# A change to a kernel

A Trainium2 kernel in raw Bass. Each change is traced through the code before it is run; then its result is given, and at the end why.

## The inputs

From the reference program:

~~~python
kernel_name = 'mk_conv_preact_d1_conv_nchw256_r2_aa4662'
_drawn_inputs = setup_inputs
def setup_inputs(seed: int=0):
    np.random.seed(seed)
    _w = jnp.asarray
    def _rec_inputs():
        import jax
        import jax.numpy as jnp
        _gk = jax.random.key(seed)
        x = -8.268e-05 + 0.9999 * jax.random.normal(jax.random.fold_in(_gk, 1), (32, 128, 56, 56), jnp.float32)
        return x
    x = _rec_inputs()
    def _L0_conv_setup():
        import jax, jax.numpy as jnp
        import numpy as np
        EPS = 0.0001
        def _zca_forward(x, weight, bias, groups=16):
            N, C, H, W = x.shape
            G = groups
            c = C // G
            M = N * H * W
            xf = jnp.transpose(x, (1, 0, 2, 3)).reshape(C, M)
            mu = jnp.mean(xf, axis=1, keepdims=True)
            xc = xf - mu
            xg = xc.reshape(G, c, M)
            cov = jnp.einsum('gim,gjm->gij', xg, xg) / M
            cov = cov + EPS * jnp.eye(c, dtype=x.dtype)
            e, v = jnp.linalg.eigh(cov)
            inv_sqrt = jax.lax.rsqrt(e)
            proj = jnp.einsum('gik,gk,gjk->gij', v, inv_sqrt, v)
            xw = jnp.einsum('gij,gjm->gim', proj, xg).reshape(C, M)
            out = xw * weight + bias
            return jnp.transpose(out.reshape(C, N, H, W), (1, 0, 2, 3))
        key = jax.random.key(seed)
        k1, k2 = jax.random.split(key)
        N, C, H, W = (32, 128, 56, 56)
        x = jax.random.normal(k1, (N, C, H, W), dtype=jnp.float32)
        weight = jax.random.uniform(k2, (C, 1), dtype=jnp.float32)
        bias = jnp.zeros((C, 1), dtype=jnp.float32)
        return {'x': x, 'weight': weight, 'bias': bias}
    _L0_conv_all = _L0_conv_setup()
    _L0_conv_in = {k: v for k, v in _L0_conv_all.items() if k in ('weight', 'bias')}
    del _L0_conv_all
    return {'x': x, 'L0_conv_weight': _L0_conv_in['weight'], 'L0_conv_bias': _L0_conv_in['bias']}
def setup_inputs(seed=0):
    import zlib
    import numpy as np
    out = dict(_drawn_inputs(seed))
    spreads = {'L0_conv_bias': (0.0, 0.1)}
    factors = {}
    for name, (base, spread) in spreads.items():
        noise = np.random.default_rng([zlib.crc32(name.encode()), seed]).standard_normal(out[name].shape)
        drawn = base * np.exp(spread * noise) if base else spread * noise
        out[name] = jnp.asarray(drawn.astype(out[name].dtype))
    for name, factor in factors.items():
        out[name] = (out[name] * factor).astype(out[name].dtype)
    return out
~~~

## The kernel

This version passes the check below. Lines that stand in the diff are not repeated here, as marked.

~~~python
from contextlib import ExitStack
import numpy as np
import concourse.bass as bass
from concourse import mybir
ALU = mybir.AluOpType
ACT = mybir.ActivationFunctionType
AX = mybir.AxisListType
F32 = mybir.dt.float32
F16 = mybir.dt.float16
P = 128
N, C, HW = 32, 128, 56 * 56
CG = 8
GROUPS = C // CG
GN = 4
TILES = N * CG // P
SAMPLES = N // TILES
RING = 3
GN_EPS, ZCA_EPS = 1e-5, 1e-4
Y_SCALE = 256.0
TRACE = 8.002
BN = 448
BN_CHUNKS = HW // BN
SPLIT = 784
SPLITS = TILES * HW // SPLIT
LOW = 392
LOWS = TILES * HW // LOW
APPLY = 448
APPLY_CHUNKS = TILES * HW // APPLY
REST = HW % P
QUADS = TILES * (HW // (4 * P)) + 1
QT = HW // (4 * P)
HALF_SLOTS = 28
POLY = [(5.140391, -5.1224), (2.54983, -0.6431659), (2.47836, -0.6337678), (2.319821, -0.6127667),
        (2.036406, -0.5746435), (1.707804, -0.5293551), (1.528766, -0.5040983), (1.500535, -0.5000757)]
ITERS = len(POLY)
HOP_MU, HOP_COV = 0, 1
HOP_M = [None] + [2 * k + 1 for k in range(1, ITERS)]
HOP_YUZ = [2 * k + 2 for k in range(ITERS)]
HOP_T = 2 * ITERS + 1
# ... lines 40 to 53 stand in the diff
for _name, _w in (("ident", P), ("avg", P), ("bmask", P), ("ones", P), ("gmask", 64), ("sel", CG),
                  ("e16", 2 * CG), ("expand", P), ("eps", CG), ("eye2", 2 * CG), ("eye15", CG),
                  ("ai", 2 * CG * ITERS)):
    COLS[_name] = (_at, _at + _w)
    _at += _w
CONST_COLS = _at
def constants():
    k = np.zeros((P, CONST_COLS), np.float32)
    p = np.arange(P)
    def put(name, a):
        lo, hi = COLS[name]
        k[:a.shape[0], lo:hi] = a
    put("ident", np.eye(P))
    put("avg", (p[:, None] // GN == p[None] // GN) / GN)
    put("bmask", p[:, None] // CG == p[None] // CG)
    put("ones", np.ones((P, P)))
    ch, part = p // 2, p % 2
# ... lines 71 to 77 stand in the diff
    put("eps", eye * (ZCA_EPS / TRACE))
    put("eye2", np.concatenate([eye, eye], 1))
    put("eye15", 1.5 * eye)
    put("ai", np.concatenate([eye * a for a, b in POLY for _ in range(2)], 1))
    return k
def zca_residual(nc: bass.Bass, x: bass.AP, weight: bass.AP, bias: bass.AP, const: bass.AP, out: bass.AP):
    with ExitStack() as ctx:
        def sb(name, shape, dt=F32):
            return ctx.enter_context(nc.sbuf_tensor(name, shape, dt))
        def ps(name, shape, dt=F32):
            return ctx.enter_context(nc.psum_tensor(name, shape, dt))
        def sem(name):
            return ctx.enter_context(nc.semaphore(name))
        x_ring = sb("x_ring", [P, RING, TILES, HW])
        hl_ring = sb("hl_ring", [P, RING, TILES, HW, 2], F16)
        out_buf = sb("out_buf", [P, TILES, HW])
        hl_t = sb("hl_t", [P, 3, 4 * P, 2], F16)
        cst = sb("cst", [P, CONST_COLS])
        wb8 = sb("wb8", [CG, 2, GROUPS])
        wb = sb("wb", [P, GROUPS, 3])
        wb_g = sb("wb_g", [P, 3])
        bn = sb("bn", [P, TILES, BN_CHUNKS, 6])
        mv = sb("mv", [P, RING, TILES, 2])
        dev = sb("dev", [P, RING, TILES])
        var = sb("var", [P, TILES])
# ... lines 103 to 113 stand in the diff
        mu = sb("mu", [P, 2 * CG])
        g_masked = sb("g_masked", [P, 64])
        g_red = sb("g_red", [P, CG])
        cov = sb("cov", [CG, CG])
        pp = sb("pp", [CG, 2 * CG])
        yuz = sb("yuz", [CG, 3 * CG])
        tz = sb("tz", [CG, CG])
        res = sb("res", [CG, CG])
        zx = sb("zx", [CG, P])
        rmu = sb("rmu", [P, CG])
        pmu = sb("pmu", [P, 1])
        shift = sb("shift", [P, 1])
        pb = sb("pb", [P, P])
        rw = sb("rw", [P, TILES])
        a_mat = sb("a_mat", [P, TILES, P])
        a_hi = sb("a_hi", [P, RING, TILES, P], F16)
        a_lo = sb("a_lo", [P, RING, TILES, P], F16)
        fin_mul = sb("fin_mul", [P, RING, TILES])
        fin_add = sb("fin_add", [P, RING, TILES])
        ps_apply = ps("ps_apply", [P, 3, 512])
        ps_turn = ps("ps_turn", [P, 2, 512])
        ps_gram = ps("ps_gram", [P, 512])
        ps_small = ps("ps_small", [P, 512])
        ps_stat = ps("ps_stat", [P, 512])
        x_landed = [[sem(f"x_landed_{r}_{s}") for s in range(TILES)] for r in range(RING)]
        out_stored = [sem(f"out_stored_{s}") for s in range(TILES)]
        const_landed = sem("const_landed")
        wb_product = sem("wb_product")
        wb_ready = sem("wb_ready")
        bn_done = sem("bn_done")
        stat_step = sem("stat_step")
        stat_mm = sem("stat_mm")
        root_done = sem("root_done")
        y_ready = sem("y_ready")
        h_ready = sem("h_ready")
        l_ready = sem("l_ready")
        turned = sem("turned")
        turn_copied = sem("turn_copied")
        gram_done = sem("gram_done")
        gram_masked = sem("gram_masked")
        gram_reduced = sem("gram_reduced")
        solve_mm = sem("solve_mm")
        solve_read = sem("solve_read")
        cov_copied = sem("cov_copied")
        res_copied = sem("res_copied")
        tail_step = sem("tail_step")
        a_hi_ready = sem("a_hi_ready")
# ... lines 161 to 167 stand in the diff
        out_dram = out.rearrange("(s n) (g c) h w -> g s n c (h w)", s=TILES, c=CG)
        def k_(name, rows=P):
            lo, hi = COLS[name]
            return cst[0:rows, lo:hi]
        ai = k_("ai", CG)
        s_mu = ps_small[:, 0:16]
        s_cov = ps_small[0:CG, 16:24]
        s_mm = ps_small[0:CG, 24:40]
        s_yuz = ps_small[0:CG, 56:80]
        s_t = ps_small[0:CG, 80:88]
        s_v = ps_small[0:CG, 88:96]
        s_zx = ps_small[0:CG, 96:224]
        s_root = ps_small[:, 224:232]
        s_mean = ps_stat[:, 0:2]
        s_var = ps_stat[:, 2:4]
        s_turn = ps_small[:, 256:512]
        s_wb = ps_small[:, 128:160]
        def wait_apart(eng, semaphore, value):
            eng.wait_ge(semaphore, value)
            eng.sem_inc(passed, 1)
        def ring_of(g, slot, c):
            return (APPLY_CHUNKS * slot + c) % 3
        def in_step(lo, i, hi=GROUPS):
            return not isinstance(i, int) or lo <= i < hi
        def pipeline(eng, step, first, loop_lo, loop_hi, last):
            for i in range(first, loop_lo):
                step(i, i % RING, (i + 1) // RING)
            with eng.Fori(0, (loop_hi - loop_lo) // RING) as trip:
                for u in range(RING):
                    step(trip * RING + (loop_lo + u), (loop_lo + u) % RING, trip + (loop_lo + u + 1) // RING)
            for i in range(loop_hi, last + 1):
                step(i, i % RING, (i + 1) // RING)
        FULL_LO, FULL_HI = 3, 3 + RING * 4
        LAST = GROUPS + 1
        assert FULL_HI + 1 <= GROUPS
        block = ctx.enter_context(nc.Block())
        @block.sync
        def _(sp):
            def load(g, slot, s):
                sp.dma_start(x_ring[:, slot, s, :], x_dram[g, s]).then_inc(x_landed[slot][s], 16)
            for s in range(TILES):
                load(0, 0, s)
            sp.dma_start(cst[:], const).then_inc(const_landed, 16)
            with nc.allow_non_contiguous_dma(reason="256 channel scalars, once"):
                sp.dma_start(wb8[:, 0, :], weight.rearrange("(g j) o -> j (g o)", j=CG)).then_inc(const_landed, 16)
                sp.dma_start(wb8[:, 1, :], bias.rearrange("(g j) o -> j (g o)", j=CG)).then_inc(const_landed, 16)
            for g in range(1, RING):
                for s in range(TILES):
                    load(g, g, s)
            def step(i, slot, visit):
                for s in range(TILES):
                    if in_step(0, i, GROUPS - RING):
                        sp.wait_ge(l_ready, LOWS * i + LOWS // TILES * (s + 1))
                        load(i + RING, slot, s)
                    if in_step(2, i, GROUPS + 2):
                        sp.wait_ge(out_ready, APPLY_CHUNKS * (i - 2) + APPLY_CHUNKS // TILES * (s + 1))
                        sp.dma_start(out_dram[i - 2, s], out_buf[:, s, :]).then_inc(out_stored[s], 16)
            pipeline(sp, step, 0, FULL_LO, FULL_LO + RING * 3, LAST)
            for s in range(TILES):
                sp.wait_ge(out_stored[s], 16 * GROUPS)
# ... lines 228 to 306 stand in the diff
                s, b = divmod(p, LOWS // TILES)
                px = slice(b * LOW, (b + 1) * LOW)
# ... lines 309 to 325 stand in the diff
                    dve.wait_ge(cov_copied, g + 1)
                    twice = cov[:].unsqueeze(1).broadcast_to([CG, 2, CG])
                    nc.vector.tensor_copy(yuz[:, 0:2 * CG].rearrange("p (a b) -> p a b", a=2), twice)
                    nc.vector.tensor_copy(yuz[:, 2 * CG:], k_("eye2", CG)[:, 0:CG])
                    nc.vector.scalar_tensor_tensor(out=pp[:].rearrange("p (a b) -> p a b", a=2), in0=twice,
                                                   scalar=POLY[0][1],
                                                   in1=ai[:, 0:2 * CG].rearrange("p (a b) -> p a b", a=2),
                                                   op0=ALU.mult, op1=ALU.add).then_inc(solve_read, 1)
                if k in HOP_M[1:]:
                    it = HOP_M.index(k)
                    dve.wait_ge(solve_mm, HOPS * g + k + 1)
                    nc.vector.scalar_tensor_tensor(out=pp[:], in0=s_mm, scalar=POLY[it][1],
                                                   in1=ai[:, 2 * CG * it:2 * CG * (it + 1)],
                                                   op0=ALU.mult, op1=ALU.add).then_inc(solve_read, 1)
                if k == HOP_V:
# ... lines 341 to 348 stand in the diff
                                            s_root.unsqueeze(1).broadcast_to([P, SAMPLES, CG]),
                                            k_("bmask").rearrange("p (n c) -> p n c", c=CG),
                                            ALU.mult).then_inc(tail_step, 1)
                    nc.vector.tensor_tensor(rmu[:], s_root, mu[:, 0:CG], ALU.mult).then_inc(tail_step, 1)
                    dve.wait_ge(pool_tail, POOL_OPS * g + 2)
                    dve.wait_ge(tail_step, TAIL_OPS * g + 2)
                    for s in range(TILES):
                        nc.vector.scalar_tensor_tensor(out=a_mat[:, s], in0=pb[:], scalar=rw[:, s:s + 1],
                                                       in1=k_("ident"), op0=ALU.mult,
                                                       op1=ALU.add).then_inc(tail_step, 1)
                    nc.vector.tensor_reduce(pmu[:], rmu[:], AX.X, ALU.add).then_inc(tail_step, 1)
                if k == HOP_TURN:
                    dve.wait_ge(a_hi_ready, g + 1)
                    nc.vector.tensor_tensor(a_lo[:, slot].rearrange("p s c -> p (s c)"), s_turn,
                                            a_hi[:, slot].rearrange("p s c -> p (s c)"),
# ... lines 364 to 370 stand in the diff
                nslot = (slot + 1) % RING
                for j in range(HALF_SLOTS):
                    if j - DVE_LAG in HOP_AT and in_step(0, i - 1):
# ... lines 374 to 379 stand in the diff
                        s, b = divmod(BN_AT.index(j), BN_CHUNKS)
                        if b == 0:
                            dve.wait_ge(x_landed[nslot][s], 16 * (visit + 1))
                        nc.vector.bn_stats(bn[:, s, b, :],
                                           x_ring[:, nslot, s, b * BN:(b + 1) * BN]).then_inc(bn_done, 1)
                    if in_step(0, i + 1):
                        if j == STAT_MEAN_AT + DVE_LAG - 1:
                            stats_rows(i + 1, nslot)
                        if j == STAT_MEAN_AT + DVE_LAG + 1:
# ... lines 389 to 401 stand in the diff
                before = q - 3 if q >= 3 else max(b for b in range(QUADS) if b % 3 == q % 3) - QUADS
                if before >= 0 or not isinstance(g, int) or g > 0:
                    act.wait_ge(gram_done, QUADS * g + before + 1)
                rows, cols = (P, 4 * P) if q < QUADS - 1 else (REST, TILES * P)
                dst = hl_t[0:rows, q % 3, 0:cols].rearrange("p c k -> p (c k)").bitcast(F32)
                nc.scalar.copy(dst, ps_turn[0:rows, q % 2, 0:cols]).then_inc(turn_copied, 1)
            def finish(g, slot, c):
                s, b = divmod(c, APPLY_CHUNKS // TILES)
                if b == 0:
                    act.wait_ge(pool_tail, POOL_OPS * (g + 1))
                    if not isinstance(g, int) or g > 0:
                        act.wait_ge(out_stored[s], 16 * g)
                act.wait_ge(applied, APPLY_CHUNKS * g + c + 1)
                bank = ring_of(g, slot, c)
                nc.scalar.activation(out_buf[:, s, b * APPLY:(b + 1) * APPLY], ps_apply[:, bank, 0:APPLY],
                                     ACT.Identity, bias=fin_add[:, slot, s:s + 1],
                                     scale=fin_mul[:, slot, s:s + 1]).then_inc(out_ready, 1)
            def read_hop(g, slot, k):
                def copy(dst, src):
                    act.wait_ge(solve_mm, HOPS * g + k + 1)
                    nc.scalar.copy(dst, src).then_inc(solve_read, 1)
                if k == HOP_MU:
                    copy(mu[:], s_mu)
                if k in HOP_YUZ[:-1]:
                    copy(yuz[:], s_yuz)
                if k == HOP_YUZ[-1]:
# ... lines 428 to 433 stand in the diff
            def step(i, slot, visit):
# ... lines 435 to 441 stand in the diff
                    if j - 1 in QUAD_AT and in_step(0, i):
                        copy_turned(i, slot, QUAD_AT.index(j - 1))
                    if j == 0 and in_step(0, i - 1):
                        copy_turned(i - 1, (slot - 1) % RING, QUADS - 1)
            pipeline(act, step, -1, FULL_LO, FULL_HI, LAST)
        @block.tensor
        def _(pe):
            def product(out_, lhsT, rhs, start=True, stop=True):
                return nc.tensor.matmul(out_, lhsT, rhs, start=start, stop=stop, skip_group_check=True)
# ... lines 451 to 460 stand in the diff
                    else:
                        s, px, n = b, HW - REST, REST
                    words = hl_ring[:, slot, s, px:px + n].rearrange("p c k -> p (c k)").bitcast(F32)
                    ins = nc.tensor.transpose(ps_turn[0:n, q % 2, b * P:(b + 1) * P], words, k_("ident"))
                ins.then_inc(turned, 1)
            def gram(g, q):
                pe.wait_ge(turn_copied, QUADS * g + q + 1)
                if q == 0 and (not isinstance(g, int) or g > 0):
                    pe.wait_ge(gram_masked, g)
                full = q < QUADS - 1
                rows, blocks = (P, 4) if full else (REST, TILES)
                for b in range(blocks):
                    for half in range(2):
                        pair = hl_t[0:rows, q % 3, b * P + half * 64:b * P + half * 64 + 64]
                        first = q == 0 and b == 0 and half == 0
                        last = not full and b == blocks - 1 and half == 1
                        ins = product(ps_gram[:, 0:64], pair.rearrange("p c k -> p (c k)"), pair[:, :, 1],
                                      start=first, stop=last)
                ins.then_inc(gram_done, 1)
            def apply(g, slot, c):
                s, b = divmod(c, APPLY_CHUNKS // TILES)
                if c == 0:
                    pe.wait_ge(solve_read, READS * (g + 1))
                if not isinstance(g, int) or APPLY_CHUNKS * g + c >= 3:
                    pe.wait_ge(out_ready, APPLY_CHUNKS * g + c - 2)
                hl = hl_ring[:, slot, s, b * APPLY:(b + 1) * APPLY]
                dst = ps_apply[:, ring_of(g, slot, c), 0:APPLY]
                product(dst, a_hi[:, slot, s], hl[:, :, 1], True, False)
                product(dst, a_hi[:, slot, s], hl[:, :, 0], False, False)
                product(dst, a_lo[:, slot, s], hl[:, :, 1], False, True).then_inc(applied, 1)
            def hop(g, slot, k):
                y, u, z = yuz[:, 0:CG], yuz[:, CG:2 * CG], yuz[:, 2 * CG:]
                p_, pt = pp[:, 0:CG], pp[:, CG:]
                ins = None
# ... lines 495 to 501 stand in the diff
                    product(s_cov, k_("sel"), g_red[:], True, False)
                    product(s_cov, g_red[:], k_("sel"), False, False)
                    ins = product(s_cov, mu[0:1, 0:CG], mu[0:1, CG:], False, True)
                if k in HOP_M[1:]:
                    product(s_mm[:, 0:CG], z, y)
                    ins = product(s_mm[:, CG:], y, z)
                if k in HOP_YUZ:
                    if k != HOP_YUZ[-1]:
                        product(s_yuz[:, 0:CG], u, p_)
                        product(s_yuz[:, CG:2 * CG], p_, u)
                    ins = product(s_yuz[:, 2 * CG:], pt, z)
                if k == HOP_T:
                    ins = product(s_t, cov[:], z)
                if k == HOP_V:
# ... lines 516 to 521 stand in the diff
                    for s in range(TILES):
                        ins = nc.tensor.transpose(s_turn[:, s * P:(s + 1) * P], a_mat[:, s], k_("ident"))
                ins.then_inc(solve_mm, 1)
            pe.wait_ge(const_landed, 48)
            product(s_wb, k_("expand", CG), wb8[:].rearrange("p a g -> p (a g)")).then_inc(wb_product, 1)
            pe.wait_ge(wb_ready, 1)
            def step(i, slot, visit):
                for j in range(HALF_SLOTS):
                    if j in HOP_AT and in_step(0, i - 1):
                        hop(i - 1, (slot - 1) % RING, HOP_AT.index(j))
                    if j in (STAT_MEAN_AT, STAT_VAR_AT) and in_step(0, i + 1):
                        g, nslot = i + 1, (slot + 1) % RING
                        if j == STAT_MEAN_AT:
                            wait_apart(pe, stat_step, STAT_OPS * g + 2)
                            product(s_mean, k_("avg"), mv[:, nslot, :, 0]).then_inc(stat_mm, 1)
                        else:
                            wait_apart(pe, stat_step, STAT_OPS * g + 5)
                            product(s_var, k_("avg"), var[:]).then_inc(stat_mm, 1)
                    if j % 2 == 0 and in_step(0, i - 2):
                        apply(i - 2, (slot - 2) % RING, j // 2)
                    if j in QUAD_AT and in_step(0, i):
                        q = QUAD_AT.index(j)
                        turn(i, slot, q)
                        if q > 0:
                            gram(i, q - 1)
                    if j == 1 and in_step(0, i - 1):
                        gram(i - 1, QUADS - 1)
            pipeline(pe, step, -1, FULL_LO, FULL_HI, LAST)
_INS = ["x", "L0_conv_weight", "L0_conv_bias"]
_OUTS = [((N, C, 56, 56), "float32")]
def kernel(**inputs):
    import numpy as _np
    import concourse.bacc as _bacc
    from concourse import mybir as _mybir
    from concourse.bass_utils import run_bass_kernel_spmd as _run
    nc = _bacc.Bacc("TRN2", target_bir_lowering=False, num_devices=1)
    arrays, args = {}, []
    for name in _INS:
        a = _np.ascontiguousarray(inputs[name])
        arrays[f"in_{name}_dram"] = a
        args.append(nc.dram_tensor(f"in_{name}_dram", a.shape, _mybir.dt.from_np(a.dtype), kind="ExternalInput").ap())
    a = constants()
    arrays["const_dram"] = a
    args.append(nc.dram_tensor("const_dram", a.shape, _mybir.dt.from_np(a.dtype), kind="ExternalInput").ap())
    for i, (shape, dtype) in enumerate(_OUTS):
        dt = _mybir.dt.from_np(_np.dtype(dtype))
        args.append(nc.dram_tensor(f"out_{i}_dram", shape, dt, kind="ExternalOutput").ap())
    zca_residual(nc, *args)
    r = _run(nc, [arrays], core_ids=[0])
    return r.results[0]["out_0_dram"]
~~~

## The check

Each version is built for the chip and then run in the instruction-level simulator with its race detector on. The run must end, and the outputs must be finite and agree with the reference within bounds. A version can fail by a data race, a semaphore race, a deadlock, NaN or inf, wrong values, a read of memory that it has not written, or a refusal by the build. The simulator fills memory that was never written with NaN and refuses most reads of bytes that still belong to an earlier tile. The race detector takes semaphore waits and drains, with what follows from them, as order. Queue order serves between TensorE's matmuls and transposes, except in the row-tile case below; on another engine it does not order a compute instruction's write after an earlier compute instruction's read, whatever the distance. It also counts as data races, when nothing orders them, two engines on one PSUM bank and 32-partition quadrant, reads included; two matmuls from different row tiles of one tiling mode into one bank and quadrant; and two Pool instructions in which different Q7 cores both read or both write the same 16 partitions, the cores being counted from each operand's start partition. A wait on an engine's compute instruction covers its earlier compute instructions. Most reads of SBUF or PSUM bytes last written under another tensor's name are refused, padding included.

## Change 1, to the kernel above

~~~diff
--- before.py
+++ after.py
@@ -40,14 +40,16 @@
 HOP_V, HOP_ROOT, HOP_TURN = HOP_T + 1, HOP_T + 2, HOP_T + 3
 HOPS = HOP_T + 4
 READS = HOPS - 1
-STAT_OPS = 10
-POOL_OPS = 5
+STAT_OPS = 12
+MEAN_OPS = 3
+POOL_OPS = 4
 TAIL_OPS = 5
-HOP_AT = [2 + k for k in range(HOP_TURN)] + [24]
-STAT_MEAN_AT, STAT_VAR_AT = 15, 17
+HOP_AT = [2] + [3 + k for k in range(1, HOP_TURN)] + [25]
+GRAM_READ_AT = 5
+STAT_MEAN_AT, STAT_VAR_AT = 13, 15
 DVE_LAG = 4
-BN_AT = [0, 2, 3, 4, 6, 7, 8, 10, 11, 12, 14, 15, 16, 17]
-LOW_AT = [(7 * p) // 4 for p in range(LOWS)]
+BN_AT = [0, 1, 2, 3, 5, 6, 7, 8, 9, 10, 12, 13, 14, 15]
+LOW_AT = [3 + (3 * p) // 2 for p in range(LOWS)]
 QUAD_AT = [3 + 2 * q for q in range(QUADS)]
 COLS = {}
 _at = 0
@@ -71,7 +73,7 @@
     put("gmask", (ch[:, None] // CG == np.arange(64)[None] // CG) * np.where(part == 1, 1.0, 2.0)[:, None]
         / (N * HW * Y_SCALE ** 2))
     put("sel", ch[:, None] % CG == np.arange(CG)[None])
-    e = (p[:, None] % CG == np.arange(CG)[None]) * (2.0 / N)
+    e = (p[:, None] % CG == np.arange(CG)[None]) / (N * Y_SCALE)
     put("e16", np.concatenate([e, -2.0 * e], 1))
     put("expand", p[None] % CG == np.arange(CG)[:, None])
     eye = np.eye(CG)
@@ -103,11 +105,9 @@
         vareps = sb("vareps", [P, TILES])
         root = sb("root", [P, TILES])
         rec = sb("rec", [P, TILES])
-        heron = sb("heron", [P, TILES])
-        std2 = sb("std2", [P, RING, TILES])
-        r_half = sb("r_half", [P, RING, TILES])
-        gmean = sb("gmean", [P, RING, TILES])
         y_mul = sb("y_mul", [P, RING, TILES])
+        neg_mean = sb("neg_mean", [P, RING, TILES])
+        y_add = sb("y_add", [P, RING, TILES])
         dr = sb("dr", [P, TILES])
         drs = sb("drs", [P, 1])
         e_dr = sb("e_dr", [P, RING, 2 * CG])
@@ -161,7 +161,7 @@
         a_lo_ready = sem("a_lo_ready")
         applied = sem("applied")
         out_ready = sem("out_ready")
-        pool_stat = sem("pool_stat")
+        mean_step = sem("mean_step")
         pool_tail = sem("pool_tail")
         passed = sem("passed")
         x_dram = x.rearrange("(s n) (g c) h w -> g s n c (h w)", s=TILES, c=CG)
@@ -228,79 +228,94 @@
         @block.gpsimd
         def _(pool):
             def split(g, slot):
-                wait_apart(pool, pool_stat, POOL_OPS * g + 2)
-                for a in range(SPLITS):
-                    s, b = divmod(a, SPLITS // TILES)
-                    px = slice(b * SPLIT, (b + 1) * SPLIT)
-                    y = x_ring[:, slot, s, px]
-                    mean, by = gmean[:, slot, s:s + 1], y_mul[:, slot, s:s + 1]
-                    if b == 0 and (not isinstance(g, int) or g >= RING):
-                        wait_apart(pool, applied, APPLY_CHUNKS * (g - RING) + APPLY_CHUNKS // TILES * (s + 1))
-                    nc.gpsimd.tensor_scalar(hl_ring[:, slot, s, px, 1], y, mean, by,
-                                            ALU.subtract, ALU.mult).then_inc(h_ready, 1)
-                    wait_apart(pool, h_ready, SPLITS * g + a + 1)
-                    nc.gpsimd.tensor_scalar(y, y, mean, by, ALU.subtract, ALU.mult).then_inc(y_ready, 1)
-            def stats_end(g, slot):
                 wait_apart(pool, stat_step, STAT_OPS * (g + 1))
-                nc.gpsimd.tensor_tensor(gmean[:, slot], mv[:, slot, :, 0], dev[:, slot],
-                                        ALU.subtract).then_inc(pool_stat, 1)
-                nc.gpsimd.tensor_scalar(y_mul[:, slot], r_half[:, slot], 2 * Y_SCALE, None,
-                                        ALU.mult).then_inc(pool_stat, 1)
-                nc.gpsimd.tensor_tensor(dr[:], dev[:, slot], r_half[:, slot], ALU.mult).then_inc(pool_stat, 1)
-                wait_apart(pool, pool_stat, POOL_OPS * g + 3)
-                nc.gpsimd.tensor_tensor(drs[:], dr[:, 0:1], dr[:, 1:2], ALU.add).then_inc(pool_stat, 1)
-                wait_apart(pool, pool_stat, POOL_OPS * g + 4)
-                nc.gpsimd.tensor_scalar(e_dr[:, slot], k_("e16"), drs[:, 0:1], None,
-                                        ALU.mult).then_inc(pool_stat, 1)
+                for a in range(SPLITS + 1):
+                    if a < SPLITS:
+                        if a % (SPLITS // TILES) == 0 and (not isinstance(g, int) or g >= RING):
+                            tiles = a // (SPLITS // TILES) + 1
+                            wait_apart(pool, applied, APPLY_CHUNKS * (g - RING) + APPLY_CHUNKS // TILES * tiles)
+                        y, h, by, plus = piece(slot, a)
+                        nc.gpsimd.tensor_scalar(h, y, by, plus, ALU.mult, ALU.add).then_inc(h_ready, 1)
+                    if a > 0:
+                        y, h, by, plus = piece(slot, a - 1)
+                        wait_apart(pool, h_ready, SPLITS * g + a)
+                        nc.gpsimd.tensor_scalar(y, y, by, plus, ALU.mult, ALU.add).then_inc(y_ready, 1)
+                    if a < MEAN_OPS:
+                        mean_of_channels(g, slot, a)
+                    if a == MEAN_OPS and in_step(0, g - 1):
+                        tail_begin(g - 1, (slot - 1) % RING)
+            def piece(slot, a):
+                s, b = divmod(a, SPLITS // TILES)
+                px = slice(b * SPLIT, (b + 1) * SPLIT)
+                return (x_ring[:, slot, s, px], hl_ring[:, slot, s, px, 1],
+                        y_mul[:, slot, s:s + 1], y_add[:, slot, s:s + 1])
+            def mean_of_channels(g, slot, a):
+                if a > 0:
+                    wait_apart(pool, mean_step, MEAN_OPS * g + a)
+                if a == 0:
+                    ins = nc.gpsimd.tensor_tensor(dr[:], dev[:, slot], y_mul[:, slot], ALU.mult)
+                if a == 1:
+                    ins = nc.gpsimd.tensor_tensor(drs[:], dr[:, 0:1], dr[:, 1:2], ALU.add)
+                if a == 2:
+                    ins = nc.gpsimd.tensor_scalar(e_dr[:, slot], k_("e16"), drs[:, 0:1], None, ALU.mult)
+                ins.then_inc(mean_step, 1)
             def tail_begin(g, slot):
                 nc.gpsimd.tensor_copy(wb_g[:], wb[:, bass.ds(g, 1), :].rearrange("p a b -> p (a b)")).then_inc(pool_tail, 1)
                 wait_apart(pool, pool_tail, POOL_OPS * g + 1)
-                nc.gpsimd.tensor_scalar(rw[:], r_half[:, slot], wb_g[:, 1:2], None, ALU.mult).then_inc(pool_tail, 1)
+                nc.gpsimd.tensor_scalar(rw[:], y_mul[:, slot], wb_g[:, 1:2], None, ALU.mult).then_inc(pool_tail, 1)
             def tail_end(g, slot):
                 wait_apart(pool, tail_step, TAIL_OPS * (g + 1))
                 nc.gpsimd.tensor_scalar(shift[:], pmu[:], wb_g[:, 0:1], wb_g[:, 2:3],
                                         ALU.mult, ALU.add).then_inc(pool_tail, 1)
                 wait_apart(pool, pool_tail, POOL_OPS * g + 3)
-                nc.gpsimd.tensor_scalar(fin_add[:, slot], gmean[:, slot], shift[:, 0:1], None,
-                                        ALU.add).then_inc(pool_tail, 1)
-                nc.gpsimd.tensor_scalar(fin_mul[:, slot], std2[:, slot], 0.5 / Y_SCALE, None,
-                                        ALU.mult).then_inc(pool_tail, 1)
+                nc.gpsimd.tensor_scalar(fin_add[:, slot], neg_mean[:, slot], -1.0, shift[:, 0:1],
+                                        ALU.mult, ALU.add).then_inc(pool_tail, 1)
             pool.wait_ge(wb_ready, 1)
             pool.wait_ge(const_landed, 48)
             def step(i, slot, visit):
-                if in_step(0, i - 1):
-                    tail_begin(i - 1, (slot - 1) % RING)
                 if in_step(0, i):
                     split(i, slot)
-                if in_step(0, i + 1):
-                    stats_end(i + 1, (slot + 1) % RING)
+                elif in_step(0, i - 1):
+                    tail_begin(i - 1, (slot - 1) % RING)
                 if in_step(0, i - 1):
                     tail_end(i - 1, (slot - 1) % RING)
             pipeline(pool, step, -1, FULL_LO, FULL_HI, LAST)
         @block.vector
         def _(dve):
-            def stat(ins, g, k):
-                ins.then_inc(stat_step, 1)
-                dve.wait_ge(stat_step, STAT_OPS * g + k)
             def stats_rows(g, slot):
                 wait_apart(dve, bn_done, TILES * BN_CHUNKS * (g + 1))
                 for s in range(TILES):
                     nc.vector.bn_aggr(mv[:, slot, s, :], bn[:, s].rearrange("p b k -> p (b k)")).then_inc(stat_step, 1)
             def stats_mean(g, slot):
                 dve.wait_ge(stat_mm, 2 * g + 1)
-                mean, v = mv[:, slot, :, 0], mv[:, slot, :, 1]
-                stat(nc.vector.tensor_tensor(dev[:, slot], mean, s_mean, ALU.subtract), g, 3)
-                stat(nc.vector.tensor_tensor(var[:], dev[:, slot], dev[:, slot], ALU.mult), g, 4)
-                stat(nc.vector.tensor_tensor(var[:], var[:], v, ALU.add), g, 5)
+                nc.vector.tensor_tensor(dev[:, slot], mv[:, slot, :, 0], s_mean, ALU.subtract).then_inc(stat_step, 1)
+                dve.wait_ge(stat_step, STAT_OPS * g + 3)
+                for s in range(TILES):
+                    d = dev[:, slot, s:s + 1]
+                    nc.vector.scalar_tensor_tensor(out=var[:, s:s + 1], in0=d, scalar=d, in1=mv[:, slot, s, 1:2],
+                                                   op0=ALU.mult, op1=ALU.add).then_inc(stat_step, 1)
+                nc.vector.tensor_tensor(neg_mean[:, slot], dev[:, slot], mv[:, slot, :, 0],
+                                        ALU.subtract).then_inc(stat_step, 1)
             def stats_var(g, slot):
                 dve.wait_ge(stat_mm, 2 * g + 2)
-                stat(nc.vector.tensor_scalar(vareps[:], s_var, GN_EPS, None, ALU.add), g, 6)
-            def stats_end(g, slot):
-                dve.wait_ge(root_done, g + 1)
-                stat(nc.vector.reciprocal(rec[:], root[:]), g, 7)
-                stat(nc.vector.tensor_tensor(heron[:], vareps[:], rec[:], ALU.mult), g, 8)
-                stat(nc.vector.tensor_tensor(std2[:, slot], heron[:], root[:], ALU.add), g, 9)
-                stat(nc.vector.reciprocal(r_half[:, slot], std2[:, slot]), g, 10)
+                nc.vector.tensor_scalar(vareps[:], s_var, GN_EPS, 0.25 / Y_SCALE ** 2,
+                                        ALU.add, ALU.mult).then_inc(stat_step, 1)
+            def stats_end(g, slot, part):
+                if part == 0:
+                    dve.wait_ge(root_done, g + 1)
+                    nc.vector.reciprocal(rec[:], root[:]).then_inc(stat_step, 1)
+                if part == 1:
+                    dve.wait_ge(stat_step, STAT_OPS * g + 8)
+                    for s in range(TILES):
+                        nc.vector.scalar_tensor_tensor(out=fin_mul[:, slot, s:s + 1], in0=vareps[:, s:s + 1],
+                                                       scalar=rec[:, s:s + 1], in1=root[:, s:s + 1],
+                                                       op0=ALU.mult, op1=ALU.add).then_inc(stat_step, 1)
+                if part == 2:
+                    dve.wait_ge(stat_step, STAT_OPS * g + 10)
+                    nc.vector.reciprocal(y_mul[:, slot], fin_mul[:, slot]).then_inc(stat_step, 1)
+                    dve.wait_ge(stat_step, STAT_OPS * g + 11)
+                    nc.vector.tensor_tensor(y_add[:, slot], neg_mean[:, slot], y_mul[:, slot],
+                                            ALU.mult).then_inc(stat_step, 1)
             def low_part(g, slot, p):
                 if p % (LOWS // SPLITS) == 0:
                     dve.wait_ge(y_ready, SPLITS * g + p // (LOWS // SPLITS) + 1)
@@ -309,17 +324,16 @@
                 hl = hl_ring[:, slot, s, px]
                 nc.vector.tensor_tensor(hl[:, :, 0], x_ring[:, slot, s, px], hl[:, :, 1],
                                         ALU.subtract).then_inc(l_ready, 1)
+            def gram_masked_blocks(g):
+                dve.wait_ge(gram_done, QUADS * (g + 1))
+                nc.vector.tensor_tensor(g_masked[:], ps_gram[:, 0:64], k_("gmask"),
+                                        ALU.mult).then_inc(gram_masked, 1)
+            def gram_sum(g):
+                dve.wait_ge(gram_masked, g + 1)
+                nc.vector.tensor_reduce(g_red[:], g_masked[:].rearrange("p (n i) -> p i n", i=CG),
+                                        AX.X, ALU.add).then_inc(gram_reduced, 1)
             def read_hop(g, slot, k):
-                def tail(ins, n):
-                    ins.then_inc(tail_step, 1)
-                    dve.wait_ge(tail_step, TAIL_OPS * g + n)
                 if k == HOP_COV:
-                    dve.wait_ge(gram_done, QUADS * (g + 1))
-                    nc.vector.tensor_tensor(g_masked[:], ps_gram[:, 0:64], k_("gmask"),
-                                            ALU.mult).then_inc(gram_masked, 1)
-                    dve.wait_ge(gram_masked, g + 1)
-                    nc.vector.tensor_reduce(g_red[:], g_masked[:].rearrange("p (n i) -> p i n", i=CG),
-                                            AX.X, ALU.add).then_inc(gram_reduced, 1)
                     dve.wait_ge(solve_mm, HOPS * g + k + 1)
                     nc.vector.scalar_tensor_tensor(out=cov[:], in0=s_cov, scalar=0.5 / TRACE, in1=k_("eps", CG),
                                                    op0=ALU.mult, op1=ALU.add).then_inc(cov_copied, 1)
@@ -341,8 +355,6 @@
                     dve.wait_ge(solve_mm, HOPS * g + k + 1)
                     nc.vector.scalar_tensor_tensor(out=res[:], in0=s_v, scalar=-0.5, in1=k_("eye15", CG),
                                                    op0=ALU.mult, op1=ALU.add).then_inc(res_copied, 1)
-                    dve.wait_ge(res_copied, g + 1)
-                    nc.vector.tensor_copy(zx[:], s_zx).then_inc(solve_read, 1)
                 if k == HOP_ROOT:
                     dve.wait_ge(solve_mm, HOPS * g + k + 1)
                     nc.vector.tensor_tensor(pb[:].rearrange("p (n c) -> p n c", c=CG),
@@ -364,7 +376,7 @@
                                             ALU.subtract).then_inc(solve_read, 1)
             dve.wait_ge(wb_product, 1)
             nc.vector.tensor_scalar(wb[:, :, 0], s_wb[:, 0:GROUPS], -1.0 / TRACE ** 0.5, None, ALU.mult)
-            nc.vector.tensor_scalar(wb[:, :, 1], s_wb[:, 0:GROUPS], 2.0 / TRACE ** 0.5, None, ALU.mult)
+            nc.vector.tensor_scalar(wb[:, :, 1], s_wb[:, 0:GROUPS], 1.0 / (Y_SCALE * TRACE ** 0.5), None, ALU.mult)
             nc.vector.tensor_copy(wb[:, :, 2], s_wb[:, GROUPS:2 * GROUPS]).then_inc(wb_ready, 1)
             dve.wait_ge(wb_ready, 1)
             def step(i, slot, visit):
@@ -374,6 +386,11 @@
                         read_hop(i - 1, (slot - 1) % RING, HOP_AT.index(j - DVE_LAG))
                     elif j - DVE_LAG + HALF_SLOTS in HOP_AT and in_step(0, i - 2):
                         read_hop(i - 2, (slot - 2) % RING, HOP_AT.index(j - DVE_LAG + HALF_SLOTS))
+                    if in_step(0, i - 1):
+                        if j == GRAM_READ_AT:
+                            gram_masked_blocks(i - 1)
+                        if j == GRAM_READ_AT + 1:
+                            gram_sum(i - 1)
                     if j in LOW_AT and in_step(0, i):
                         low_part(i, slot, LOW_AT.index(j))
                     if j in BN_AT and in_step(0, i + 1):
@@ -389,13 +406,13 @@
                             stats_mean(i + 1, nslot)
                         if j == STAT_VAR_AT + DVE_LAG + 1:
                             stats_var(i + 1, nslot)
-                        if j == STAT_VAR_AT + DVE_LAG + 3:
-                            stats_end(i + 1, nslot)
+                        if 0 <= j - (STAT_VAR_AT + DVE_LAG + 3) < 3:
+                            stats_end(i + 1, nslot, j - (STAT_VAR_AT + DVE_LAG + 3))
             pipeline(dve, step, -1, FULL_LO, FULL_HI, LAST)
         @block.scalar
         def _(act):
             def stats_root(g, slot):
-                act.wait_ge(stat_step, STAT_OPS * g + 6)
+                act.wait_ge(stat_step, STAT_OPS * g + 7)
                 nc.scalar.activation(root[:], vareps[:], ACT.Sqrt).then_inc(root_done, 1)
             def copy_turned(g, slot, q):
                 act.wait_ge(turned, QUADS * g + q + 1)
@@ -428,6 +445,8 @@
                     copy(yuz[:, 2 * CG:], s_yuz[:, 2 * CG:])
                 if k == HOP_T:
                     copy(tz[:], s_t)
+                if k == HOP_V:
+                    copy(zx[:], s_zx)
                 if k == HOP_TURN:
                     act.wait_ge(solve_mm, HOPS * g + k + 1)
                     nc.scalar.copy(a_hi[:, slot].rearrange("p s c -> p (s c)"), s_turn).then_inc(a_hi_ready, 1)
@@ -435,7 +454,7 @@
                 for j in range(HALF_SLOTS):
                     if j in HOP_AT and in_step(0, i - 1):
                         read_hop(i - 1, (slot - 1) % RING, HOP_AT.index(j))
-                    if j == STAT_VAR_AT + 3 and in_step(0, i + 1):
+                    if j == STAT_VAR_AT + 2 and in_step(0, i + 1):
                         stats_root(i + 1, (slot + 1) % RING)
                     if j % 2 == 1 and in_step(0, i - 2):
                         finish(i - 2, (slot - 2) % RING, j // 2)
@@ -451,10 +470,11 @@
             def turn(g, slot, q):
                 s = min(q // QT, TILES - 1)
                 end = min((q - s * QT + 1) * 4 * P, HW) if q < QUADS - 1 else HW
-                wait_apart(pe, l_ready, LOWS * g + LOWS // TILES * s + (end - 1) // LOW + 1)
-                before = q - 2 if q >= 2 else max(b for b in range(QUADS) if b % 2 == q % 2) - QUADS
-                if before >= 0 or not isinstance(g, int) or g > 0:
-                    wait_apart(pe, turn_copied, QUADS * g + before + 1)
+                low = LOWS * g + LOWS // TILES * s + (end - 1) // LOW + 1
+                if q < QUADS - 1:
+                    pe.wait_ge(l_ready, low)
+                else:
+                    wait_apart(pe, l_ready, low)
                 for b in range(4 if q < QUADS - 1 else TILES):
                     if q < QUADS - 1:
                         s, px, n = q // QT, (q % QT * 4 + b) * P, P
@@ -495,7 +515,7 @@
                 if k != HOP_TURN and (not isinstance(g, int) or READS * g + k > 0):
                     wait_apart(pe, solve_read, READS * g + k)
                 if k == HOP_MU:
-                    wait_apart(pe, pool_stat, POOL_OPS * (g + 1))
+                    wait_apart(pe, mean_step, MEAN_OPS * (g + 1))
                     ins = product(s_mu, k_("ones"), e_dr[:, slot])
                 if k == HOP_COV:
                     wait_apart(pe, gram_reduced, g + 1)
@@ -516,6 +536,7 @@
                     product(s_v, z, tz[:])
                     ins = product(s_zx, z, k_("expand", CG))
                 if k == HOP_ROOT:
+                    wait_apart(pe, res_copied, g + 1)
                     ins = product(s_root, zx[:], res[:])
                 if k == HOP_TURN:
                     wait_apart(pe, tail_step, TAIL_OPS * g + 4)
~~~

### Trace

1. Hunks, in order.
- Constants: STAT_OPS 10→12, POOL_OPS 5→4, MEAN_OPS 3, new HOP_AT, STAT_*_AT, BN_AT, LOW_AT, GRAM_READ_AT.
- `put("e16")` scale becomes 1/(N·Y_SCALE).
- Tiles: heron, std2, r_half, gmean go; neg_mean and y_add come (3 slots).
- Semaphore pool_stat becomes mean_step.
- Pool: split is pipelined with `y*by+plus`, takes in mean_of_channels and tail_begin; fin_mul leaves tail_end.
- DVE: stats rewritten and now write fin_mul; gram read moves to j=5 and 6; the zx copy is removed; wb scale changes.
- ACT: root waits for stat 7, its slot is STAT_VAR_AT+2; a zx copy is added at HOP_V.
- PE: turn loses its turn_copied wait; HOP_MU waits mean_step; HOP_ROOT waits res_copied.

2. Algebra. vareps = (var+eps)/512², so root = std/512. `fin_mul = vareps*rec + root` = 2·root = std/256, the old std2·0.5/256. y_mul = 256/std; neg_mean = dev − mean = −gmean; y_add = −gmean·y_mul. rw = y_mul·wb1 with wb1 scaled by 1/(256·√TRACE), giving 1/(std·√TRACE) as before. e16 times the sum of dev·256/std gives dev/(std·N) as before. fin_add = gmean + shift. The values agree.

3. Counts. stat_step per group: bn_aggr 2, dev 3, var 4 and 5, neg_mean 6, vareps 7, rec 8, fin_mul 9 and 10, y_mul 11, y_add 12. This is STAT_OPS = 12. The PE wait at 5 covers both var columns, and the root wait at 7 covers vareps. pool_tail: wb_g, rw, shift, fin_add = 4; the wait at 3 covers shift. mean_step: 3. solve_read: hops 0 to 18 and 20 make 20 = READS; HOP_V's increment moves from DVE to ACT, so hop 19's wait for 20g+19 still counts.

4. Turn's removed wait. Does anything still guard ps_turn[q%2]? TILES=2, QT=6, QUADS=13, QUAD_AT 3..27. Before turn(q), gram(q-2) ran at the previous quad and waited turn_copied ≥ 13g+q-1, so copy q-2 is done. For q=0 and 1, `gram(i - 1, QUADS - 1)` at j=1 waited for all 13 copies of the previous group. Closed by `pe.wait_ge(turn_copied, QUADS * g + q + 1)`.

5. Gram read. Could PE's HOP_COV at j=4 deadlock on gram_reduced? gram(i-1,12) runs at PE j=1, earlier in PE's order; DVE reads it at j=5 and reduces at j=6, its earlier waits at j=3 and 4 being for y_ready of group i. Pool's split(i) waits for stat_step 12(i+1), made in step i-1, and applied of group i-3. No cycle shows in the printed lines.

6. HOP_V. PE writes `product(s_v, z, tz[:])` and `ins = product(s_zx, ...)`, then one solve_mm increment. s_v is ps_small[0:8, 88:96] and s_zx is ps_small[0:8, 96:224]: one [128, 512] fp32 tensor, 2 KiB per partition, one bank, quadrant 0. Who reads them now? DVE waits `solve_mm, HOPS * g + k + 1` and reads s_v into res. ACT's `copy(zx[:], s_zx)` waits for the same solve_mm value and nothing else. Before, DVE read both in turn. Does any line put one after the other? The removed `dve.wait_ge(res_copied, g + 1)` was on DVE; the new res_copied wait is on PE at HOP_ROOT, after both reads. DVE's wait names no solve_read of this hop, and ACT's names no res_copied. For g=0, k=18, both engines wait for solve_mm ≥ 19 and are released together. The Trainium skill's PSUM page says that ScalarE and VectorE reading one bank and quadrant at once raise PSUM_COLLISION, disjoint columns and read against read included. This suspicion becomes a finding, in step i=1.

7. fin_mul. It moved from Pool's tail to DVE's stats of group i+1, in slot (slot+1)%3. ACT's finish(i-2) reads `scale=fin_mul[:, slot, s:s + 1]` in slot (slot-2)%3, which is the same slot. At i=2, DVE writes group 3's values into slot 0 at j = 15+4+3+1 = 23, while ACT reads group 0's there at j=1,3,...,27 (14 chunks, tile 1 from c=7). DVE's root_done wait covers ACT only up to j=17 before its finish, thus c ≤ 7. DVE's hop read at j=22 (k=15) waits on PE, which waited for ACT's k=14 copy, also at j=17, so it covers no more. y_ready leads through Pool to applied of group i-3 only, and x_landed leads to older work. Chunks 8 to 10 read column 1 with no order against the DVE write of it. Group 3's scale can reach group 0's output: a second race, whose result can also be wrong values.

8. neg_mean and y_mul in the same slot. Pool's tail_end(i-2) reads neg_mean in step i-1, before split(i); DVE's low_part(i) waits y_ready before stats_mean at j=18, so that overwrite is ordered. y_mul's readers on Pool (split and rw of group i-2) are earlier still. These hold, unlike fin_mul.

9. zx and res rewrites. ACT's zx copy of the next group follows PE hop 18, after PE's hop 19 of the previous group in PE order. res likewise follows a later solve_mm. No fault there.

10. Weighing. Counts, algebra and the dropped turn wait hold. Two unordered pairs remain: DVE's s_v read against ACT's s_zx read in one PSUM bank, met first in step 1 and in every group, and fin_mul's overwrite in step 2. No deadlock or earlier refusal shows. The forecast is a data race, reported first at the PSUM bank ps_small at HOP_V.

Verdict before the run: it fails with a data race (chance of passing: 3 in 100).

### Result

The version failed with a data race.

~~~text
PsumBankConflict: PSUM bank conflict (core 0): Activation READ(ps_small) and the earlier DVE READ(ps_small) both use PSUM bank 6, partitions 0-31, and nothing orders them: the earlier instruction is DVE instruction #126 and engine Activation is only synchronized with DVE instructions through #118.
Prior Instruction I-962 : DVE TensorScalarPtr wait:S[solve_mm]>=19 out=[dt.float32@res_set:[[8, 8], [1, 8]]] in=[dt.float32@ps_small_set+88:[[512, 8], [1, 8]], -0.5, dt.float32@cst_set+752:[[888, 8], [1, 8]]] op0=AluOpType.mult reverse0=False op1=AluOpType.add reverse1=False apply_transpose=False is_tensor_scalar_addr=False is_scalar_tensor_tensor=True is_tensor_tensor_scan=False negate_second_output=False  update:S[res_copied]++1
Current Instruction I-1783 : ACT TensorCopy wait:S[solve_mm]>=19 out=[dt.float32@zx_set:[[128, 8], [1, 128]]] in=[dt.float32@ps_small_set+96:[[512, 8], [1, 128]]]  update:S[solve_read]++1
~~~

## Trying a fix

Step 6: I-962 is DVE's s_v read and I-1783 ACT's `copy(zx[:], s_zx)`, both released by solve_mm>=19 on bank 6. ACT must wait for res_copied. The other race, step 7's fin_mul overwrite, is mended through a std tile copied at HOP_ROOT.

~~~diff
--- before.py
+++ after.py
@@ -107,4 +107,5 @@
         rec = sb("rec", [P, TILES])
         y_mul = sb("y_mul", [P, RING, TILES])
+        std = sb("std", [P, RING, TILES])
         neg_mean = sb("neg_mean", [P, RING, TILES])
         y_add = sb("y_add", [P, RING, TILES])
@@ -308,10 +309,10 @@
                     dve.wait_ge(stat_step, STAT_OPS * g + 8)
                     for s in range(TILES):
-                        nc.vector.scalar_tensor_tensor(out=fin_mul[:, slot, s:s + 1], in0=vareps[:, s:s + 1],
+                        nc.vector.scalar_tensor_tensor(out=std[:, slot, s:s + 1], in0=vareps[:, s:s + 1],
                                                        scalar=rec[:, s:s + 1], in1=root[:, s:s + 1],
                                                        op0=ALU.mult, op1=ALU.add).then_inc(stat_step, 1)
                 if part == 2:
                     dve.wait_ge(stat_step, STAT_OPS * g + 10)
-                    nc.vector.reciprocal(y_mul[:, slot], fin_mul[:, slot]).then_inc(stat_step, 1)
+                    nc.vector.reciprocal(y_mul[:, slot], std[:, slot]).then_inc(stat_step, 1)
                     dve.wait_ge(stat_step, STAT_OPS * g + 11)
                     nc.vector.tensor_tensor(y_add[:, slot], neg_mean[:, slot], y_mul[:, slot],
@@ -369,4 +370,5 @@
                                                        in1=k_("ident"), op0=ALU.mult,
                                                        op1=ALU.add).then_inc(tail_step, 1)
+                    nc.vector.tensor_copy(fin_mul[:, slot], std[:, slot])
                     nc.vector.tensor_reduce(pmu[:], rmu[:], AX.X, ALU.add).then_inc(tail_step, 1)
                 if k == HOP_TURN:
@@ -447,4 +449,5 @@
                     copy(tz[:], s_t)
                 if k == HOP_V:
+                    act.wait_ge(res_copied, g + 1)
                     copy(zx[:], s_zx)
                 if k == HOP_TURN:
~~~

ACT's zx read now follows DVE's s_v read; DVE reaches it without needing ACT beyond j=20, so no cycle. The fin_mul copy runs after PE hop 19, hence after ACT's finish three groups back, and pmu's tail_step count carries it through pool_tail to the next reader. Counts stay the same and std takes 24 bytes per partition. Remaining risk: a further unordered pair that the first message hid. Chance of passing: 84 in 100.

The patched version passed the check.

The run confirms that both reads and the `fin_mul` rewrite are ordered in the patched version, which was not run on a chip. Neither hunk was tested alone, and no run reported the `fin_mul` race. The patch cures the faults. It gives up the overlap of the two reads and adds a vector copy per group. `wait_apart(pe, res_copied, g + 1)` could now go, since hop 19 waits for `solve_read`.

## Why change 1 failed

The deciding rule is the message's and the Trainium skill's PSUM page's: two engines on one bank and quadrant collide. Before the change one engine made both reads. By that page, reads that collide on a chip end the run with error status 1004 and can return wrong data. Not run on a chip.

For `fin_mul`, the rule is that a slot's rewrite must be ordered after another engine's last read of it. Pool's write in `tail_end` was, through `tail_step` and that step's hops.

The trace in hindsight. The forecast before the first run was right, and step 6 decided it. The forecast of the patched version held as well.

Step 5 is false in "its earlier waits at j=3 and 4 being for y_ready". `low_part` waits only when p is even, so p=1 at j=4 waits for nothing. The vector engine also waits for `x_landed` at j=0 and `a_hi_ready` at j=1. The step's finding of no deadlock rested on printed lines; the patched version's pass supports it.

No run showed step 7's race: the first check stopped before it, and the patched version no longer has it.

To carry over. When a change moves one of two PSUM accesses, reads included, to another engine, check that waits order the two accesses themselves wherever both lie in one bank and quadrant, even at disjoint columns; a wait on the later consumer does not. When it moves a write to an earlier stage, check again that the slot's old readers have finished.
